# A change to a kernel

A Trainium2 kernel in raw Bass. Each change is traced through the code before it is run; then its result is given, and at the end why.

## The inputs

From the reference program:

~~~python
kernel_name = 'mk_early_fusion_d2_tok_img1024_r4_2afa81'
~~~

The reference program's inputs, by name, type and shape:

~~~text
x: float32 [8, 256, 256, 1]
txt: float32 [8, 32, 256]
L0_tok_Wa: float32 [1024, 1]
L0_tok_ba: float32 [1]
L0_tok_Wd1: float32 [3072, 3]
L0_tok_bd1: float32 [3]
L0_tok_Wd2: float32 [12288, 3]
L0_tok_bd2: float32 [3]
L0_tok_Wd3: float32 [49152, 3]
L0_tok_bd3: float32 [3]
L0_attn_Wq: float32 [256, 256]
L0_attn_bq: float32 [256]
L0_attn_Wk: float32 [256, 256]
L0_attn_bk: float32 [256]
L0_attn_Wv: float32 [256, 256]
L0_attn_bv: float32 [256]
L0_ffn_router_weight: float32 [8, 256]
L0_ffn_correction_bias: float32 [8]
L0_ffn_w_gate: float32 [8, 256, 128]
L0_ffn_w_up: float32 [8, 256, 128]
L0_ffn_w_down: float32 [8, 128, 256]
L0_ffn_sw_gate: float32 [256, 128]
L0_ffn_sw_up: float32 [256, 128]
L0_ffn_sw_down: float32 [128, 256]
L1_attn_Wq: float32 [256, 256]
L1_attn_bq: float32 [256]
L1_attn_Wk: float32 [64, 256]
L1_attn_bk: float32 [64]
L1_attn_Wv: float32 [64, 256]
L1_attn_bv: float32 [64]
L1_attn_Wo: float32 [256, 256]
L1_attn_bo: float32 [256]
L1_ffn_gate_w: float32 [8, 256]
L1_ffn_lb_bias: float32 [8]
L1_ffn_expert_gate_w: float32 [8, 128, 256]
L1_ffn_expert_up_w: float32 [8, 128, 256]
L1_ffn_expert_down_w: float32 [8, 256, 128]
L1_ffn_shared_gate_w: float32 [256, 256]
L1_ffn_shared_up_w: float32 [256, 256]
L1_ffn_shared_down_w: float32 [256, 256]
~~~

## The kernel

This version passes the check below. Parts that the changes do not touch are left out, as marked.

~~~python
from contextlib import ExitStack
import concourse.bass as bass
from concourse import mybir
ALU = mybir.AluOpType
ACT = mybir.ActivationFunctionType
AX_X = mybir.AxisListType.X
F32 = mybir.dt.float32
F32R = mybir.dt.float32r
ds = bass.ds
P = 128
IMGS = 8
RG = P // IMGS
SIDE = 256
D = 256
KC = D // P
ROWS = SIDE // RG
TXT_T = 2
NT = ROWS + TXT_T
TOK = NT * P
POS = TOK // IMGS
GT = 3
NG = NT // GT
GW = GT * P
REST = NT - GT
NPW = 4
NE = 8
LN_EPS = 1e-5
BIG = 3.0e38
NGQ, HPG, HD = 4, 4, 16
HQ = HPG * POS
KT = 96
NKT = POS // KT
CW = 384
NCH = NGQ * NKT * (HQ // CW)
NU = NCH // 2
NRA, NRB = 4, 5
NQB = 3
NS = NGQ * HQ // P
TILE, MROW = 64, 48
NSH = NS // 2
NAV = NGQ * NKT
NCK = (3 * (RG * SIDE // 2 // 2 + RG * SIDE // 4 // 4 + RG * SIDE // 8 // 8) + RG * SIDE // 8 // 8) // P
WT_C = NCK * 3 * RG + RG + RG
WCOLS = {0: (9 * KC * P, 9 * KC * P, 9 * D), 1: (10 * KC * P, 10 * KC * P, 10 * D)}
def wait(eng, sem, value):
    if isinstance(value, int) and value <= 0:
        return
    eng.wait_ge(sem, value)
class Own:
    def __init__(self, eng, sem):
        self.eng, self.sem, self.n, self.base = eng, sem, 0, 0
    def __call__(self, ins):
        ins.then_inc(self.sem, 1)
        self.n += 1
    def settle(self):
        self.eng.wait_ge(self.sem, self.base + self.n)
    def loop(self, lo, hi, per, body):
        start = self.base + self.n
        with self.eng.Fori(lo, hi) as i:
            self.base, self.n = start + (i - lo) * per, 0
            body(i)
            assert self.n == per, (self.n, per)
        self.base, self.n = start + (hi - lo) * per, 0
def build(nc, A, out):
# ... lines 65 to 68 left out
    def at(name, shape, dt, off):
        size = 4
        for n in shape[1:]:
            size *= n
        assert off % 32 == 0 and off + size <= end, (name, off, size, end)
        return nc.alloc_sbuf_tensor_at(name, shape, dt, offset=off)
    def keep(name, shape, dt=F32):
        size = 4
        for n in shape[1:]:
            size *= n
        t = at(name, shape, dt, top[0])
        top[0] += (size + 31) // 32 * 32
        return t
    h = keep("h", [P, NT, D])
    xTh = keep("xTh", [P, KC, TOK], F32R)
# ... lines 84 to 107 left out
    def seq(name, shape, dt=F32, cur=o):
        size = 4
        for n in shape[1:]:
            size *= n
        t = at(name, shape, dt, cur[0])
        cur[0] += (size + 31) // 32 * 32
        return t
    NLV = 3
# ... lines 116 to 141 left out
    FW = 3 * 10 * D * 4
# ... lines 143 to 155 left out
    PT = seq("PT", [P, GT, P], cur=wk)
# ... lines 157 to 168 left out
    def w_part(t, L, part):
        ne = 9 + L
        a = sum(WCOLS[L][:part])
        v = t[:, a:a + WCOLS[L][part]]
        return v.rearrange("p (e k i) -> p e k i", e=ne, k=KC) if part < 2 else v.rearrange("p (e d) -> p e d", e=ne)
# ... lines 174 to 188 left out
    QS = [seq(f"QS{p}", [P, NGQ // 2 * HQ], F32R, cur=k1) for p in range(NQB)]
    KS = [seq(f"KS{p}", [P, NGQ // 2 * POS], F32R, cur=k1) for p in range(NQB)]
    PR = seq("PR", [P, (NRA + NRB) * 3, CW], cur=k1)
    VA = [seq(f"VA{p}", [P, NKT, NGQ, 32], cur=k1) for p in range(2)]
# ... lines 193 to 195 left out
    MX = seq("MX", [P, 2, P], cur=k1)
# ... lines 197 to 200 left out
    SW = NGQ * HPG * POS // P
# ... lines 202 to 216 left out
    PS = ctx.enter_context(nc.psum_tensor("PS", [P, 8, 512], F32))
    scrH = nc.dram_tensor("scrH", (IMGS, P, 3, POS), F32, kind="Internal").ap()
    scrL = nc.dram_tensor("scrL", (IMGS, P, 3, POS), F32, kind="Internal").ap()
    scrS = nc.dram_tensor("scrS", (IMGS, HPG, NGQ, POS), F32, kind="Internal").ap()
    scrR = nc.dram_tensor("scrR", (IMGS, HPG, NGQ, POS), F32, kind="Internal").ap()
    scrM = nc.dram_tensor("scrM", (IMGS, 2, NS, P), F32, kind="Internal").ap()
    S = {}
    def sem(name):
        if name not in S:
            S[name] = ctx.enter_context(nc.semaphore(name))
        return S[name]
# ... lines 228 to 247 left out
    block = ctx.enter_context(nc.Block())
    def group_ps(bank):
        return PS[:, bank:bank + 2, :].rearrange("p b (t c) -> p (b t) c", t=2)[:, 0:GT, :]
    def img(t, i):
        return t.rearrange("p (j c) -> p j c", j=NT)[:, :, ds(i * RG, RG)]
    def stack_in(eng, i, a):
        eng.wait_ge(s["e_out"], 32 * (i + 1))
        wait(eng, s["e_st"], (i - 2) * NU)
        for n, src in enumerate((scrH, scrH, scrL)):
            r = TILE * a + n * HD
            eng.dma_start(QS[i % NQB][r:r + HD, :].bitcast(F32).rearrange("d (h q) -> d h q", h=8),
                         src[i, :, a, :].rearrange("(h d) q -> d h q", d=HD)).then_inc(s[f"e_in{a + 2 * (i % 2)}"], 16)
        for n, src in enumerate((scrH, scrL, scrH)):
            r = TILE * a + n * HD
            eng.dma_start(KS[i % NQB][r:r + HD, :].bitcast(F32).rearrange("d (g q) -> d g q", g=2),
                         src[i, a * 2 * HD:(a + 1) * 2 * HD, 2, :].rearrange("(g d) q -> d g q", d=HD)).then_inc(s[f"e_in{a + 2 * (i % 2)}"], 16)
# ... lines 264 to 287 left out
        def minus_ones(p):
            for a in range(2):
                r = TILE * a + MROW
                sp.dma_start(KS[p][r:r + 2, :].bitcast(F32), neg1[:, :]).then_inc(s["d_wo"], 16)
        def stack_out(i):
            sp.wait_ge(s["e_split"], 3 * (i + 1))
            sp.dma_start(scrH[i], qh[:, :, :].bitcast(F32)).then_inc(s["e_out"], 16)
            sp.dma_start(scrL[i], ql[:, :, :].bitcast(F32)).then_inc(s["e_out"], 16)
        def max_out(i, b):
            sp.wait_ge(s["e_msplit"], 2 * i + b + 1)
            for n, src in enumerate((Mh, Ml)):
                sp.dma_start(scrM[i, n, b * NSH:(b + 1) * NSH], src[:, b].bitcast(F32)).then_inc(s["e_mout"], 16)
        def max_in(i, b):
            sp.wait_ge(s["e_mout"], 32 * (2 * i + b + 1))
            for a in range(2):
                r, c = TILE * a + MROW, b * NSH + a * (NSH // 2)
                sp.dma_start(QS[i % NQB][r:r + 2, b * HQ:(b + 1) * HQ].bitcast(F32),
                             scrM[i, :, c:c + NSH // 2].rearrange("n c r -> n (c r)")).then_inc(s[f"e_min{b}"], 16)
# ... lines 306 to 313 left out
        for it in range(1, IMGS + 2):
# ... lines 315 to 346 left out
        def l0(i):
            pool.wait_ge(s["b_aqk"], 2 * i + 1)
            wait(pool, s["b_d2"], i)
            nc.gpsimd.tensor_tensor(qs[:, :], qsq[:, 0], qsq[:, 1], ALU.add)
            pool.wait_ge(s["b_aqk"], 2 * i + 2)
            nc.gpsimd.tensor_tensor(ks[:, :], ksq[:, 0], ksq[:, 1], ALU.add).then_inc(s["b_qs"], 1)
            pool.wait_ge(s["b_xn"], i + 1)
            for t in range(GT):
                nc.gpsimd.tensor_tensor(h[:, ds(i * GT + t, 1), :].squeeze(1), h[:, ds(i * GT + t, 1), :].squeeze(1), bv0[:, :], ALU.add).then_inc(s["b_hb"], 1)
            pool.wait_ge(s["w_hi0"], i + 1)
            nc.gpsimd.tensor_tensor(W_l[0][:, ds(i * n0, n0)], W_raw[0][:, ds(i * n0, n0)], W_h[0][:, ds(i * n0, n0)].bitcast(F32), ALU.subtract).then_inc(s["w_split0"], 1)
# ... lines 358 to 365 left out
        def low_halves(i):
            for m in range(3):
                pool.wait_ge(s["e_hi3"], 3 * i + m + 1)
                if m == 0:
                    wait(pool, s["e_out"], 32 * i)
                nc.gpsimd.tensor_tensor(ql[:, m], qf[i % 2][:, m], qh[:, m].bitcast(F32), ALU.subtract).then_inc(s["e_split"], 1)
# ... lines 372 to 386 left out
        def divide(i):
            pool.wait_ge(s["e_rb"], 16 * 2 * HPG * (i + 1))
            nc.gpsimd.tensor_tensor(recb[:, :, :], yr[i % 3][:, :, :], recb[:, :, :], ALU.mult).then_inc(s["e_y"], 1)
            pool.wait_ge(s["e_y"], i + 1)
            for q in range(NGQ // 2):
                nc.gpsimd.tensor_tensor(img(yT[:, q, :], i), recb[:, 2 * q, :].rearrange("p (j c) -> p j c", j=NT),
                                        recb[:, 2 * q + 1, :].rearrange("p (j c) -> p j c", j=NT), ALU.add).then_inc(s["e_yt"], 1)
        for it in range(1, IMGS + 3):
# ... lines 395 to 408 left out
    def _(act):
        A_ = nc.scalar.activation
# ... lines 411 to 426 left out
        def std(a, n):
            roots[0] += 1
            act.wait_ge(s["var_ready"], roots[0])
            A_(rstd[:, a:a + n], mt[:, 0, a:a + n], ACT.Sqrt).then_inc(s["std_ready"], 1)
        std(0, GT)
        n0 = sum(WCOLS[0]) // NG
        def ln_hi(i):
            act.wait_ge(s["b_T"], i + 1)
            wait(act, s["b_v"], i)
            A_(xwh[:, :, :].rearrange("p k (t c) -> p t k c", t=GT), group_ps(2).rearrange("p t (k c) -> p t k c", k=KC), ACT.Copy).then_inc(s["b_hi"], 1)
        def l0(i, prev, cur, nxt):
# ... lines 438 to 441 left out
            if prev:
                act.wait_ge(s["b_pt"], i)
                wait(act, s["b_av"], i - 1)
                A_(PT[:, :, :], PS[:, 7, 0:GW].rearrange("p (t c) -> p t c", t=GT), ACT.Copy).then_inc(s["b_ptev"], 1)
            if cur:
                act.wait_ge(s["b_dqk"], 2 * i + 2)
# ... lines 448 to 470 left out
        std(0, REST)
        def high(c, g, bank):
            act.wait_ge(s[f"{c}_T"], g + 1)
            A_(xTh[:, :, ds(g * GW, GW)].rearrange("p k (t c) -> p t k c", t=GT), group_ps(bank).rearrange("p t (k c) -> p t k c", k=KC), ACT.Copy).then_inc(s[f"{c}_hi"], 1)
        def logits(L, g, b, bank):
            act.wait_ge(s[f"f{L}_lg"], g + 1)
            A_(lgT[:, b], PS[0:NE, bank, 0:GW], ACT.Copy).then_inc(s[f"f{L}_lgT"], 1)
        def prep(c, off, L=None):
            for g in range(NG):
                high(c, g, g % 2 * 2 + off)
                if g == 1:
                    std(REST, GT)
                if L is not None and g:
                    logits(L, g - 1, (g - 1) % 2, 6)
            if L is not None:
                logits(L, NG - 1, 1, 6)
        def sigmoid(L, bank):
            if L == 0:
                act.wait_ge(s["f0_lgt"], NG)
                A_(sc[:, :, :], PS[:, bank, 0:NT * NE].rearrange("p (j e) -> p j e", e=NE), ACT.Sigmoid).then_inc(s["f0_sig"], 1)
            else:
                act.wait_ge(s["f1_lraw"], 1)
                A_(sc[:, :, :], sc[:, :, :], ACT.Sigmoid).then_inc(s["f1_sig"], 1)
        def experts(L, gu):
            ne = 9 + L
            def body(r):
                for k in range(gu * ne):
                    n = r * (gu * ne) + k
                    b = k % 2
                    act.wait_ge(s[f"f{L}_gu"], n + 1)
                    A_(sg[:, b], PS[:, b, 0:GW], ACT.Silu).then_inc(s[f"f{L}_silu"], 1)
                    act.wait_ge(s[f"f{L}_mul"], n + 1)
                    wait(act, s[f"f{L}_dn"], n - 1)
                    A_(ah[:, b], aa[:, b], ACT.Copy).then_inc(s[f"f{L}_ah"], 1)
            turns = NG // gu
            body(0)
            with act.Fori(1, turns) as r:
                body(r)
# ... lines 509 to 515 left out
        def ring_free(G, ring, a):
            if G >= ring:
                act.wait_ge(s["e_avt"], values_done(G - ring, a))
        def high_part(i, m):
            act.wait_ge(s["e_prev"], 3 * i + m + 1)
            if m == 0:
                wait(act, s["e_out"], 32 * i)
            A_(qh[:, m], qf[i % 2][:, m], ACT.Copy).then_inc(s["e_hi3"], 1)
        def turn(it):
            for U in range(NU):
                for k, n in y_at(U - 1):
                    if live(it, k):
                        y_raw(it - k, n)
                if U - 1 == VT_U and live(it, 1):
                    i = it - 1
                    if i == 0:
                        act.wait_ge(s["e_const"], 3)
                    act.wait_ge(s["e_vt"], i + 1)
                    wait(act, s["e_avt"], (i - 1) * NAV)
                    for kt in range(NKT):
                        ins = A_(VA[i % 2][0:KT, kt, :, :].rearrange("p (a x) (b d) -> p a (x b) d", x=2, b=2)[:, :, 0:4:3, :],
                                 PS[0:KT, 7, kt * P + 64:kt * P + P].rearrange("p (a b d) -> p a b d", a=2, b=2), ACT.Copy)
                    ins.then_inc(s["e_va"], 1)
                if live(it, 2):
                    i = it - 2
                    act.wait_ge(s["e_st"], i * NU + U + 1)
                    G = (i * NU + U) // 3
                    if U % 3 == 0:
                        ring_free(G, NRA, 0)
                        ring_free(G, NRB, 1)
                    ca, cb = ring_at(G, 0) + U % 3, ring_at(G, 1) + U % 3
                    b = 2 * (U % 2)
                    A_(PR[0:KT, ca:cb + 1:cb - ca, :], PS[0:KT, b:b + 2, 0:CW], ACT.Exp).then_inc(s["e_exp"], 1)
                if U - 1 in PR_U and live(it, -1) and it > 0:
                    high_part(it + 1, PR_U.index(U - 1))
                if live(it, 3) and not last_image(it - 3):
                    i = it - 3
                    if U in SUM_U:
                        b = SUM_U.index(U)
                        act.wait_ge(s["e_yr"], NGQ * (i + 1))
                        r = 0 if b else HD
                        act.dma_start(scrS[i, :, b::2], yr[i % 3][r:P:32, b::2, :]).then_inc(s["e_so"], 16)
                    if U == SM_U:
                        act.wait_ge(s["e_so"], 32 * (i + 1))
                        wait(act, s["e_rec"], i)
                        act.dma_start(sm[:, :], scrS[i].rearrange("h g q -> (h g q)").rearrange("(p c) -> p c", c=SW)).then_inc(s["e_sums"], 16)
                    if U == RO_U:
                        act.wait_ge(s["e_rec"], i + 1)
                        act.dma_start(scrR[i].rearrange("h g q -> (h g q)").rearrange("(p c) -> p c", c=SW), rec[:, :]).then_inc(s["e_ro"], 16)
                if live(it, 4) and not last_image(it - 4) and U in RB_U and it < IMGS + 2:
                    inverses_in(it - 4, RB_U.index(U))
            if it == IMGS + 1:
                for n in range(len(RB_U)):
                    inverses_in(IMGS - 2, n)
        def inverses_in(i, n):
            hh, b = divmod(n, 2)
            if n == 0:
                act.wait_ge(s["e_ro"], 16 * (i + 1))
                wait(act, s["e_yt"], NGQ // 2 * i)
            r = 32 * hh + HD * b
            act.dma_start(recb[r:r + HD, b::2, :], scrR[i, hh, b::2].unsqueeze(0).broadcast_to([HD, NGQ // 2, POS])).then_inc(s["e_rb"], 16)
        def y_raw(i, n):
            act.wait_ge(s["e_avt"], NAV * i + NKT * (n + 1))
            wait(act, s["e_y"], i - 2)
            A_(yr[i % 3][:, Y_G[n]], PS[:, 6, 0:POS], ACT.Copy).then_inc(s["e_yr"], 1)
        for m in range(3):
            high_part(0, m)
# ... lines 583 to 585 left out
        for it in range(1, IMGS + 3):
# ... lines 587 to 602 left out
    def _(dve):
        V = nc.vector
# ... lines 605 to 619 left out
        def invert(a, n):
            roots[0] += 1
            dve.wait_ge(s["std_ready"], roots[0])
            own(V.reciprocal(rstd[:, a:a + n], rstd[:, a:a + n]))
            own.settle()
        src = x_in[:, :, :]
        for n in range(NLV):
            sv4 = src.rearrange("p r (c t) -> p r c t", t=2)
            for a in range(2 if n == 0 else 1):
                z = slice(a * ROWS // 2, (a + 1) * ROWS // 2) if n == 0 else slice(None)
                if n == 0:
                    dve.wait_ge(s[f"d_x{a}"], 16)
# ... lines 632 to 639 left out
            if n == NLV - 1:
                V.tensor_tensor(app[n], lv[:, :, 0, :], lv[:, :, 1, :], ALU.add).then_inc(s["t_det"], 1)
            else:
                own(V.tensor_tensor(app[n], lv[:, :, 0, :], lv[:, :, 1, :], ALU.add))
                own.settle()
# ... lines 645 to 674 left out
        for n in (2, 1, 0):
# ... lines 676 to 679 left out
            own(V.scalar_tensor_tensor(out=lv[:, :, 0, :], in0=det[n][:, 0], scalar=wts[:, c:c + 1], in1=u, op0=ALU.mult, op1=ALU.add))
            own(V.scalar_tensor_tensor(out=lv[:, :, 1, :], in0=det[n][:, 0], scalar=wts[:, c:c + 1], in1=u, op0=ALU.mult, op1=ALU.subtract, reverse1=True))
            dve.wait_ge(s["dsc_ready"], 3 - n)
            own(V.scalar_tensor_tensor(out=hv[:, :, 0, :], in0=det[n][:, 1], scalar=wts[:, c + 1:c + 2], in1=dsc[n][:, :, :], op0=ALU.mult, op1=ALU.add))
            own(V.scalar_tensor_tensor(out=hv[:, :, 1, :], in0=det[n][:, 1], scalar=wts[:, c + 1:c + 2], in1=dsc[n][:, :, :], op0=ALU.mult, op1=ALU.subtract))
            own.settle()
            dst = app[n - 1][:, :, :] if n else h[:, 0:ROWS, :]
            dv = dst.rearrange("p r (c t) -> p r c t", t=2)
            own(V.tensor_tensor(dv[:, :, :, 0], lo[n][:, :, :], hi[n][:, :, :], ALU.add))
# ... lines 689 to 692 left out
        def bn(j, tile):
            return V.bn_stats(stats[:, ds(j, 1), :].squeeze(1), tile)
        for j in range(GT):
            own(bn(j, h[:, j, :]))
        own.settle()
        moments(0, GT)
        def normalise(dst, j):
            return V.tensor_scalar(dst, h[:, ds(j, 1), :].squeeze(1), mv[:, ds(j, 1), 0:1].squeeze(1),
                                   rstd[:, ds(j, 1)], ALU.subtract, ALU.mult)
        def xn_group(i):
            wait(dve, s["b_T"], i)
            for t in range(GT):
                ins = normalise(xn[:, t], i * GT + t)
            ins.then_inc(s["b_xn"], 1)
        def ln_lo(i):
            dve.wait_ge(s["b_hi"], i + 1)
            V.tensor_tensor(xwl[:, :, :].rearrange("p k (t c) -> p t k c", t=GT), group_ps(2).rearrange("p t (k c) -> p t k c", k=KC),
                            xwh[:, :, :].rearrange("p k (t c) -> p t k c", t=GT).bitcast(F32), ALU.subtract).then_inc(s["b_x"], 1)
        def l0(i, prev, cur, nxt):
            if nxt:
                xn_group(i + 1)
            if cur:
                dve.wait_ge(s["b_qk"], i + 1)
                wait(dve, s["b_d2"], i)
                for m in range(2):
                    ins = V.tensor_scalar(qT[:, m], PS[:, m, 0:GW], bqk0[:, m:m + 1], None, ALU.add)
                ins.then_inc(s["b_dqk"], 1)
                for m in range(2):
                    ins = V.tensor_scalar(km2[:, m], PS[:, 2 + m, 0:GW], bqk0[:, 2 + m:3 + m], -2.0, ALU.add, ALU.mult)
                ins.then_inc(s["b_dqk"], 1)
            if prev:
# ... lines 724 to 762 left out
        invert(GT, REST)
        l0(0, False, True, True)
        own.loop(1, NG - 1, 1 + 3 * GT + 1, lambda i: l0(i, True, True, True))
        l0(NG - 1, True, True, False)
        own.settle()
        moments(0, REST)
        def xn_(c, g, buf):
            for t in range(GT):
                ins = normalise(buf[:, t], g * GT + t)
            ins.then_inc(s[f"{c}_xn"], 1)
        def low(c, g, bank):
            dve.wait_ge(s[f"{c}_hi"], g + 1)
            V.tensor_tensor(xTl[:, :, ds(g * GW, GW)].rearrange("p k (t c) -> p t k c", t=GT), group_ps(bank).rearrange("p t (k c) -> p t k c", k=KC),
                            xTh[:, :, ds(g * GW, GW)].rearrange("p k (t c) -> p t k c", t=GT).bitcast(F32), ALU.subtract).then_inc(s[f"{c}_lo"], 1)
        def prep(c, buf, off):
            for g in range(NG):
                low(c, g, g % 2 * 2 + off)
                if g + 2 == NG - 1:
                    invert(REST, GT)
                if g + 2 < NG:
                    xn_(c, g + 2, buf[:, g % 2])
        def bias_logits():
            dve.wait_ge(s["f1_lgt"], NG)
            V.tensor_tensor(sc[:, :, :], PS[:, 7, 0:NT * NE].rearrange("p (j e) -> p j e", e=NE),
                            lb1[:, :].unsqueeze(1).broadcast_to([P, NT, NE]), ALU.add).then_inc(s["f1_lraw"], 1)
        def compare(L):
            if L == 0:
# ... lines 790 to 813 left out
                key = sv
            else:
                dve.wait_ge(s["f1_sig"], 1)
                key = sc
# ... lines 818 to 822 left out
        def weigh(L):
# ... lines 824 to 836 left out
            if L == 0:
                own(V.tensor_tensor(cmb[:, :, 0:NE], t3[:, :, :], rcp, ALU.mult))
                own.settle()
                return
            own(V.tensor_tensor(sv[:, :, :], t3[:, :, :], rcp, ALU.mult))
            own.settle()
# ... lines 843 to 846 left out
        def average():
            dve.wait_ge(s["f1_sum"], 1)
            own(V.tensor_scalar(t1[:, 0, :], PS[:, 7, 0:NE], 1.0, None, ALU.max))
            own.settle()
            own(V.reciprocal(t1[:, 1, :], t1[:, 0, :]))
            own.settle()
            own(V.tensor_tensor(t1[:, 2, :], PS[:, 7, NE:2 * NE], t1[:, 1, :], ALU.mult))
            own.settle()
            own(V.tensor_tensor(cmb[:, :, 0:NE], t2[:, :, :], t1[:, 2:3, :].broadcast_to([P, NT, NE]), ALU.mult))
            own.settle()
        def experts(L, gu, before_last=None):
            ne = 9 + L
            per = gu * ne
            def gated(n, k):
                b = k % 2
                dve.wait_ge(s[f"f{L}_silu"], n + 1)
                wait(dve, s[f"f{L}_ah"], n - 1)
                V.tensor_tensor(aa[:, b], sg[:, b], PS[:, 2 + b, 0:GW], ALU.mult).then_inc(s[f"f{L}_mul"], 1)
            def low(n, k):
                b = k % 2
                dve.wait_ge(s[f"f{L}_ah"], n + 1)
                wait(dve, s[f"f{L}_dn"], n - 1)
                V.tensor_tensor(al[:, b], aa[:, b], ah[:, b].bitcast(F32), ALU.subtract).then_inc(s[f"f{L}_al"], 1)
            def tile_stats(n, g, t):
                dve.wait_ge(s["f0_acc"], n + 1 - t)
                bn(g * GT + t, h[:, ds(g * GT + t, 1), :].squeeze(1)).then_inc(s["f0_st"], 1)
            def accumulate(n, g, e, k):
                b = 4 + 2 * (k % 2)
                dve.wait_ge(s[f"f{L}_dn"], n + 1)
                wait(dve, s[f"f{L}_acc"], n)
                for t in range(GT):
                    hj = h[:, ds(g * GT + t, 1), :].squeeze(1)
                    ins = V.scalar_tensor_tensor(out=hj, in0=PS[:, b + t // 2, (t % 2) * D:(t % 2) * D + D],
                                                 scalar=cmb[:, ds(g * GT + t, 1), e:e + 1].squeeze(1), in1=hj, op0=ALU.mult, op1=ALU.add)
                ins.then_inc(s[f"f{L}_acc"], 1)
            def body(r, first=False):
                for k in range(per):
                    n = r * per + k
                    if first and k == 0:
                        compare(L)
                    gated(n, k)
                    if first and k == 1 and L == 1:
                        average()
                    low(n, k)
                    if first and k == 0:
                        weigh(L)
                    g = r * gu + (k - 1) // ne
                    if not first or k >= 1:
                        accumulate(n - 1, g, (k - 1) % ne, (k - 1) % per)
                    if L == 0 and (k - 1) % ne < GT and (not first or k >= 1 + ne):
                        tile_stats(n - 2, g - 1, (k - 1) % ne)
            assert per % 2 == 0
            body(0, True)
            with dve.Fori(1, NG // gu) as r:
                body(r)
            if before_last is not None:
                before_last()
            accumulate(NG * ne - 1, NG - 1, ne - 1, per - 1)
            dve.wait_ge(s[f"f{L}_acc"], NG * ne)
        def ahead(c, buf):
            invert(0, REST)
            xn_(c, 0, buf[:, 0])
            xn_(c, 1, buf[:, 1])
        ahead("c", xnc)
        l0(NG, True, False, False)
        own.settle()
        moments(REST, GT)
        prep("c", xnc, 2)
        def before_last():
            dve.wait_ge(s["f0_st"], REST)
            moments(0, REST)
            ahead("e", xn1)
# ... lines 919 to 924 left out
        def query_rows(i, m):
            dve.wait_ge(s["e_pr"], 3 * i + m + 1)
            wait(dve, s["e_split"], 3 * (i - 1))
            if m == 2:
                wait(dve, s["e_vt"], i - 1)
            V.tensor_scalar(qf[i % 2][:, m], PS[:, project_bank(i, m), 0:POS], bq1[:, m:m + 1], (0.25, 0.25, 1.0)[m], ALU.add, ALU.mult).then_inc(s["e_prev"], 1)
        def turn(it):
            for U in range(NU):
                k, c = s_at(U)
                if live(it, k):
                    i, hf = it - k, c // (NSH // 2)
                    dve.wait_ge(s["e_s"], NSH * i + c + 1)
                    if i == 0 and c == 0:
                        dve.wait_ge(s["e_const"], 2)
                    if c % (NSH // 2) == 0:
                        wait(dve, s["e_mT"], 2 * i - 1 + hf)
                    b, z = max_bank(it, c), c % (NSH // 2)
                    V.tensor_reduce(MX[:, hf, z:z + NSH // 2 + 1:NSH // 2], PS[:, b:b + 2, 0:POS], AX_X, ALU.max).then_inc(s["e_mx"], 1)
                if U in PR_U and live(it, -1) and it > 0:
                    query_rows(it + 1, PR_U.index(U))
                for i, b in maxima_at(it, U):
                    dve.wait_ge(s["e_mT"], 2 * i + b + 1)
                    wait(dve, s["e_mout"], 32 * (2 * i + b - 1))
                    own(V.tensor_copy(Mh[:, b], PS[0:NSH, 7, 0:P]))
                    own.settle()
                    V.tensor_tensor(Ml[:, b], PS[0:NSH, 7, 0:P], Mh[:, b].bitcast(F32), ALU.subtract).then_inc(s["e_msplit"], 1)
                if U == REC_U and live(it, 3) and not last_image(it - 3):
                    i = it - 3
                    dve.wait_ge(s["e_sums"], 16 * (i + 1))
                    wait(dve, s["e_ro"], 16 * i)
                    V.reciprocal(rec[:, :], sm[:, :]).then_inc(s["e_rec"], 1)
                for n in last_at(it, U):
                    g = Y_G[n]
                    b = (qf[0][:, 0], qf[0][:, 1], qf[0][:, 2], qf[1][:, 0])[g]
                    if n == 0:
                        dve.wait_ge(s["e_split"], 3 * IMGS)
                    dve.wait_ge(s["e_sb"], n + 1)
                    own(V.reciprocal(b, PS[:, 7, 0:POS]))
                    own.settle()
                    dve.wait_ge(s["e_yr"], NGQ * (IMGS - 1) + n + 1)
                    V.scalar_tensor_tensor(out=b, in0=yr[(IMGS - 1) % 3][:, g], scalar=halves[:, g % 2:g % 2 + 1], in1=b, op0=ALU.mult, op1=ALU.mult)\
                        .then_inc(s["e_yl"], 1)
                    if g % 2:
                        a = (qf[0][:, 0], qf[0][:, 2])[g // 2]
                        dve.wait_ge(s["e_yl"], n + 1 + g // 2)
                        V.tensor_tensor(img(yT[:, g // 2, :], IMGS - 1), a.rearrange("p (j c) -> p j c", j=NT), b.rearrange("p (j c) -> p j c", j=NT), ALU.add)\
                            .then_inc(s["e_yl"], 1)
        for m in range(6):
            query_rows(m // 3, m % 3)
        for it in range(1, IMGS + 3):
# ... lines 975 to 977 left out
        def residual(g):
            z = slice(g * GT, g * GT + GT)
            dve.wait_ge(s["g_wo"], g + 1)
            V.tensor_tensor(h[:, z, :], group_ps(2 * (g % 3)), h[:, z, :], ALU.add).then_inc(s["g_res"], 1)
            dve.wait_ge(s["g_res"], g + 1)
            for t in range(GT):
                own(bn(g * GT + t, h[:, g * GT + t, :]))
        def low_weights(c):
            z = slice(c * n1, c * n1 + n1)
            dve.wait_ge(s["w_hi1"], c + 1)
            V.tensor_tensor(W_l[1][:, z], W_raw[1][:, z], W_h[1][:, z].bitcast(F32), ALU.subtract).then_inc(s["w_split1"], 1)
        def ready_rows(g):
            wait(dve, s["p_T"], g - 1)
            xn_("p", g, xnp[:, g % 2])
# ... lines 992 to 1008 left out
    def _(pe):
        M = nc.tensor.matmul
        def split3(out_, pairs, start=True, stop=True):
            n = len(pairs)
            for c, (wh, wl, xh, xl) in enumerate(pairs):
                M(out_, wh, xh, start=(start and c == 0), stop=False)
                M(out_, wl, xh, start=False, stop=False)
                ins = M(out_, wh, xl, start=False, stop=(stop and c == n - 1))
            return ins
        def warm_up(n):
            for _ in range(n):
                M(PS[:, 6, 0:GW].rearrange("p (t c) -> p t c", t=GT), ones[:, :], same_img[:, :].unsqueeze(1).broadcast_to([P, GT, P]), start=True, stop=True)
        def det_transposes(j):
            pe.wait_ge(s["t_det"], (1, 1, 2, 2, 3, 3, 5, 10)[j])
            wait(pe, s["t_ev"], j - 5)
            flat = [det[n][:, :, :, :].rearrange("p b r c -> p (b r c)") for n in range(NLV)]
            n0, n1 = sizes[0] // P, sizes[1] // P
            for c in range(4 * j, 4 * j + 4):
                at_ = flat[0][:, c * P:c * P + P] if c < n0 else flat[1][:, (c - n0) * P:(c - n0) * P + P] if c < n0 + n1 \
                    else flat[2][:, (c - n0 - n1) * P:(c - n0 - n1) * P + P]
                ins = nc.tensor.transpose(PS[:, j % 6, c % 4 * P:c % 4 * P + P], at_, ident[:, :])
            ins.then_inc(s["t_T"], 1)
        def det_dots(j):
            pe.wait_ge(s["t_ev"], j + 1)
            n0, n1 = sizes[0] // P, sizes[1] // P
            for c in range(4 * j, 4 * j + 4):
                a, first, last = (96, 0, n0 - 1) if c < n0 else (48, n0, n0 + n1 - 1) if c < n0 + n1 else (0, n0 + n1, n0 + n1 + 1)
                ins = M(PS[:, 6, a:a + 48], detT[:, c * P:c * P + P], wT[:, c * 48:c * 48 + 48], start=(c == first), stop=(c == last))
            if j == NCK // 4 - 1:
                ins = M(PS[:, 6, 144:144 + RG], detT[:, (NCK - 1) * P:NCK * P], wT[:, NCK * 48:NCK * 48 + RG], start=True, stop=True)
                ins.then_inc(s["t_acc"], 1)
        pe.wait_ge(s["d_const"], 16 * 5)
# ... lines 1041 to 1050 left out
        pe.wait_ge(s["dots_ready"], 1)
        M(PS[:, 7, 0:10], same_img[:, :], lg[:, :], start=True, stop=True).then_inc(s["dots_sum"], 1)
        def transposes(i):
            pe.wait_ge(s["b_xn"], i + 1)
            wait(pe, s["b_dqk"], 2 * i)
            for t in range(GT):
                for k in range(KC):
                    c = (t % 2) * D + k * P
                    ins = nc.tensor.transpose(PS[:, 2 + t // 2, c:c + P], xn[:, t, k * P:k * P + P], ident[:, :])
            ins.then_inc(s["b_T"], 1)
        def l0(i, prev, cur, nxt):
            if cur:
                pe.wait_ge(s["b_x"], i + 1)
                wait(pe, s["b_res"], i - 1)
                for m in range(4):
                    c = (m % 2) * P
                    ins = split3(PS[:, m, 0:GW], [(qkv_h[:, m // 2, k, c:c + P], qkv_l[:, m // 2, k, c:c + P], xwh[:, k], xwl[:, k]) for k in range(KC)])
                ins.then_inc(s["b_qk"], 1)
            if prev:
# ... lines 1070 to 1079 left out
            if prev:
# ... lines 1081 to 1084 left out
                for t in range(GT):
                    ins = M(PS[:, t // 2, (t % 2) * D:(t % 2) * D + D], PT[:, t], v_sb[:, t], start=True, stop=True)
                ins.then_inc(s["b_av"], 1)
            if nxt:
                transposes(i + 1)
            if cur:
                pe.wait_ge(s["b_qs"], i + 1)
                wait(pe, s["b_dm"], i)
                for t in range(GT):
                    o_ = PS[:, 6, t * P:t * P + P]
                    c = slice(t * P, t * P + P)
                    M(o_, ones[:, :], ks[:, c], start=True, stop=False)
                    M(o_, qs[:, c], ones[:, :], start=False, stop=False)
                    M(o_, qT[:, 0, c], km2[:, 0, c], start=False, stop=False)
                    ins = M(o_, qT[:, 1, c], km2[:, 1, c], start=False, stop=True)
                ins.then_inc(s["b_d2"], 1)
        pe.wait_ge(s["qkv_split"], 1)
# ... lines 1102 to 1104 left out
        transposes(0)
        l0(0, False, True, True)
        l0(1, True, True, True)
        with pe.Fori(2, NG - 1) as i:
            l0(i, True, True, True)
        l0(NG - 1, True, True, False)
        l0(NG, True, False, False)
        def transpose_group(c, g, buf, bank):
            pe.wait_ge(s[f"{c}_xn"], g + 1)
            for t in range(GT):
                for k in range(KC):
                    at_ = (t % 2) * D + k * P
                    ins = nc.tensor.transpose(PS[:, bank + t // 2, at_:at_ + P], buf[:, t, k * P:k * P + P], ident[:, :])
            ins.then_inc(s[f"{c}_T"], 1)
        def router(L, c, g, bank):
            pe.wait_ge(s[f"{c}_lo"], g + 1)
            pe.wait_ge(s[f"{c}_hi"], g + 1)
            wait(pe, s[f"f{L}_lgT"], g)
            split3(PS[0:NE, bank, 0:GW], [(rwh[L][:, k], rwl[L][:, k], xTh[:, k, ds(g * GW, GW)], xTl[:, k, ds(g * GW, GW)]) for k in range(KC)])\
                .then_inc(s[f"f{L}_lg"], 1)
        def router_back(L, g, b, bank):
            pe.wait_ge(s[f"f{L}_lgT"], g + 1)
            for t in range(GT):
                c = (g * GT + t) * NE
                ins = nc.tensor.transpose(PS[:, bank, c:c + NE], lgT[:, b, t * P:t * P + P], ident[0:NE, 0:NE])
            ins.then_inc(s[f"f{L}_lgt"], 1)
        def prep(c, buf, off, L=None):
            def two(r, first=False):
                for b in range(2):
                    g = 2 * r + b
                    if not first:
                        pe.wait_ge(s[f"{c}_lo"], g - 1)
                    transpose_group(c, g, buf[:, b], 2 * b + off)
                    if L is not None and not (first and b == 0):
                        router(L, c, g - 1, 6)
                    if L is not None and not first:
                        router_back(L, g - 2, b, 7)
            two(0, True)
            if L is None:
                with pe.Fori(1, NG // 2) as r:
                    two(r)
            else:
                for r in range(1, NG // 2):
                    two(r)
                router(L, c, NG - 1, 6)
                router_back(L, NG - 2, 0, 7)
                router_back(L, NG - 1, 1, 7)
        def experts(L, gu):
            ne = 9 + L
            per = gu * ne
            Gh, Gl = w_part(W_h[L], L, 0), w_part(W_l[L], L, 0)
            Uh, Ul = w_part(W_h[L], L, 1), w_part(W_l[L], L, 1)
            Dh, Dl = w_part(W_h[L], L, 2), w_part(W_l[L], L, 2)
            def gate_up(n, g, e, k):
                b = k % 2
                wait(pe, s[f"f{L}_mul"], n - 1)
                xs = [(xTh[:, c, ds(g * GW, GW)], xTl[:, c, ds(g * GW, GW)]) for c in range(KC)]
                split3(PS[:, b, 0:GW], [(Gh[:, e, c], Gl[:, e, c], *xs[c]) for c in range(KC)])
                split3(PS[:, 2 + b, 0:GW], [(Uh[:, e, c], Ul[:, e, c], *xs[c]) for c in range(KC)]).then_inc(s[f"f{L}_gu"], 1)
            def down(n, e, k):
                b = k % 2
                pe.wait_ge(s[f"f{L}_al"], n + 1)
                wait(pe, s[f"f{L}_acc"], n - 1)
                for t in range(GT):
                    c = slice(t * P, t * P + P)
                    ins = split3(PS[:, 4 + 2 * b + t // 2, (t % 2) * D:(t % 2) * D + D], [(ah[:, b, c], al[:, b, c], Dh[:, e], Dl[:, e])])
                ins.then_inc(s[f"f{L}_dn"], 1)
            def body(r, first=False):
                for k in range(per):
                    n = r * per + k
                    gate_up(n, r * gu + k // ne, k % ne, k)
                    if L == 1 and first and k == 2:
                        pe.wait_ge(s["f1_tot"], 1)
                        M(PS[:, 7, 0:2 * NE], ones[:, :], tot[:, :], start=True, stop=True).then_inc(s["f1_sum"], 1)
                    if not first or k >= 1:
                        down(n - 1, (k - 1) % ne, (k - 1) % per)
            body(0, True)
            with pe.Fori(1, NG // gu) as r:
                body(r)
            down(NG * ne - 1, ne - 1, per - 1)
        pe.wait_ge(s["rw_split0"], 2)
        prep("c", xnc, 2, 0)
        pe.wait_ge(s["w_split0"], NG)
        experts(0, 2)
        prep("e", xn1, 0)
        last = [None]
        def wait_misc():
            if last[0] is not None:
                wait(pe, s[last[0][0]], last[0][1])
        def project(i, m):
            bank = project_bank(i, m)
            if i > 1:
                wait_misc()
                last[0] = ("e_prev", 3 * i + m + 1)
            split3(PS[:, bank, 0:POS].rearrange("p (j c) -> p j c", j=NT),
                   [(a1h[:, k, m * P:m * P + P], a1l[:, k, m * P:m * P + P], img(xTh[:, k, :], i), img(xTl[:, k, :], i)) for k in range(KC)]).then_inc(s["e_pr"], 1)
        def scores(i, U):
            g, kt, cc = U // 9, U % 9 // 3, U % 3
            for a in range(2):
                r = slice(TILE * a, TILE * a + MROW + 2)
                ins = M(PS[0:KT, 2 * (U % 2) + a, 0:CW], KS[i % NQB][r, g * POS + kt * KT:g * POS + kt * KT + KT],
                        QS[i % NQB][r, g * HQ + cc * CW:g * HQ + cc * CW + CW], start=True, stop=True, tile_position=(TILE * a, 0))
            ins.then_inc(s["e_st"], 1)
        def row_scores(i, c, bank):
            g = c // (NSH // 2)
            for a in range(2):
                r = slice(TILE * a, TILE * a + MROW)
                ins = M(PS[:, bank + a, 0:POS], QS[i % NQB][r, c * P:c * P + P], KS[i % NQB][r, g * POS:g * POS + POS],
                        start=True, stop=True, tile_position=(TILE * a, 0))
            ins.then_inc(s["e_s"], 1)
        def values(i, n, kt):
            half, a = n // 2, n % 2
            G = i * NU // 3 + half * NKT + kt
            pe.wait_ge(s["e_exp"], 3 * G + 3)
            if n == 0 and kt == 0:
                pe.wait_ge(s["e_va"], i + 1)
                pe.wait_ge(s["e_const"], 4)
            if kt == 0:
                wait(pe, s["e_yr"], NGQ * i + n)
            c0 = ring_at(G, a)
            for hh in range(HPG):
                ins = M(PS[32 * hh:32 * hh + 32, 6, 0:POS], VA[i % 2][:, kt, Y_G[n], :],
                        PR[:, c0:c0 + 3, :].rearrange("p c w -> p (c w)")[:, hh * POS:hh * POS + POS],
                        start=(kt == 0), stop=(kt == NKT - 1), tile_position=(0, 32 * hh))
            ins.then_inc(s["e_avt"], 1)
        def keep_busy(n):
            for _ in range(n):
                M(PS[:, 6, POS:512], xTh[:, 0, 0:P], xTh[:, 1, 0:512 - POS], start=True, stop=True)
        def turn(it):
            for U in range(NU):
                keep_busy(busy_at(it, U))
                if live(it, 2):
                    i = it - 2
                    if U == 0:
                        pe.wait_ge(s["e_min0"], 32 * (i + 1))
                        if it == 2:
                            pe.wait_ge(s["d_wo"], 16 * (1 + 2 * NQB))
                            pe.wait_ge(s["e_mx"], NSH + S_LEAD)
                    if U == NU // 2:
                        pe.wait_ge(s["e_min1"], 32 * (i + 1))
                    wait(pe, s["e_exp"], i * NU + U - 1)
                    scores(i, U)
                k, c = s_at(U)
                if live(it, k):
                    i = it - k
                    if c == 0:
                        for a in range(2):
                            pe.wait_ge(s[f"e_in{a + 2 * (i % 2)}"], 16 * 6 * (i // 2 + 1))
                        if i == 0:
                            pe.wait_ge(s["e_prev"], 6)
                    wait(pe, s["e_mx"], NSH * i + c - (1 if early(it) else 0))
                    row_scores(i, c, max_bank(it, c))
                for k, n, kt in av_at(U):
                    if live(it, k):
                        values(it - k, n, kt)
                if U in PR_U and live(it, -1) and it > 0:
                    project(it + 1, PR_U.index(U))
                if U == VT_U and live(it, 1):
                    pe.wait_ge(s["e_prev"], 3 * it)
                    wait_misc()
                    for kt in range(NKT):
                        ins = nc.tensor.transpose(PS[0:KT, 7, kt * P:kt * P + P], qf[(it - 1) % 2][:, 2, kt * KT:kt * KT + KT], ident[:, :])
                    ins.then_inc(s["e_vt"], 1)
                    last[0] = ("e_va", it)
                for n in last_at(it, U):
                    pe.wait_ge(s["e_yr"], NGQ * (IMGS - 1) + n + 1)
                    if n:
                        pe.wait_ge(s["e_yl"], n)
                    else:
                        wait_misc()
                    M(PS[:, 7, 0:POS], spread[:, Y_G[n] % 2], yr[(IMGS - 1) % 3][:, Y_G[n]], start=True, stop=True).then_inc(s["e_sb"], 1)
                for i, b in maxima_at(it, U):
                    pe.wait_ge(s["e_mx"], NSH * i + NSH // 2 * (b + 1))
                    wait_misc()
                    nc.tensor.transpose(PS[:, 7, 0:P], MX[:, b], ident[:, :]).then_inc(s["e_mT"], 1)
                    last[0] = ("e_msplit", 2 * i + b + 1)
        pe.wait_ge(s["e_a1"], 1)
        pe.wait_ge(s["e_lo"], NG)
        pe.wait_ge(s["e_hi"], NG)
        for m in range(6):
            project(m // 3, m % 3)
        pe.wait_ge(s["e_prev"], 6)
        warm_up(WARM)
        last[0] = ("e_prev", 6)
        for it in range(1, IMGS + 3):
            turn(it)
        warm_up(3)
        pe.wait_ge(s["e_yt"], NGQ // 2 * (IMGS - 1))
        pe.wait_ge(s["e_yl"], NGQ + 2)
        def out_project(g):
            wait(pe, s["g_res"], g - 2)
            for t in range(GT):
                j = g * GT + t
                b = 2 * (g % 3) + t // 2
                for q in range(NGQ // 2):
                    ins = M(PS[:, b, (t % 2) * D:(t % 2) * D + D], yT[:, q, j * P:j * P + P], wo[:, q, :], start=(q == 0), stop=(q == NGQ // 2 - 1))
            ins.then_inc(s["g_wo"], 1)
        def late_transposes(g):
            if g < 3:
                pe.wait_ge(s["g_res"], NG)
            else:
                pe.wait_ge(s["p_lo"], g - 2)
            transpose_group("p", g, xnp[:, g % 2], 2 * (g % 3))
        for g in range(NG):
            out_project(g)
        warm_up(WARM_P)
        late_transposes(0)
        late_transposes(1)
        for g in range(NG):
            router(1, "p", g, 6)
            if g + 2 < NG:
                late_transposes(g + 2)
            if g:
                router_back(1, g - 1, (g - 1) % 2, 7)
        router_back(1, NG - 1, 1, 7)
        pe.wait_ge(s["w_split1"], NG)
        experts(1, 3)
    ctx.close()
PR_U = [7, 12, 16]
VT_U = 8
MT_U = [11, 3]
SUM_U, SM_U, REC_U, RO_U, RB_U = [9, 10], 14, 16, 17, list(range(4, 12))
WARM_P = 12
S_LEAD = -2
WARM = 16
Y_G = [0, 2, 1, 3]
AV_U = [9, 10, 11, 13, 14, 15, 18, 19, 20, 22, 23, 24]
def s_at(U):
    c = S_LEAD + U
    return (1, c) if c >= 0 else (2, c + NSH)
def maxima_at(it, U):
    return [(it - 1 - b, b) for b in range(2) if MT_U[b] == U and live(it, 1 + b)]
def busy_at(it, U):
    if it == 1 or (it == 2 and U < AV_U[0]):
        return 4
    return 0
def av_at(U):
    return [(k, m // NKT, m % NKT) for k in (3, 2) for m in range(NAV) if AV_U[m] == U + (k - 2) * NU]
def y_at(U):
    return [(k, n) for k, n, kt in av_at(U) if kt == NKT - 1]
def ring_at(G, a):
    return 3 * (NRA + G % NRB if a else G % NRA)
def values_done(G, a):
    i, z = divmod(G, 2 * NKT)
    return i * NAV + z // NKT * 2 * NKT + a * NKT + z % NKT + 1
def last_image(i):
    return i == IMGS - 1
def last_at(it, U):
    if it < IMGS + 1:
        return []
    return [n for k in (2, 3) if last_image(it - k) for kk, n in y_at(U - 2) if kk == k]
def early(it):
    return it < 2
def max_bank(it, c):
    return (4, 0)[c % 2] if early(it) else 4
def project_bank(i, m):
    return ((2, 3, 7), (4, 5, 6))[i][m] if i < 2 else 7
def live(it, back):
    return 0 <= it - back < IMGS
def kernel(x, txt, L0_tok_Wa, L0_tok_ba, L0_tok_Wd1, L0_tok_bd1, L0_tok_Wd2, L0_tok_bd2, L0_tok_Wd3, L0_tok_bd3,
           L0_attn_Wq, L0_attn_bq, L0_attn_Wk, L0_attn_bk, L0_attn_Wv, L0_attn_bv,
           L0_ffn_router_weight, L0_ffn_correction_bias, L0_ffn_w_gate, L0_ffn_w_up, L0_ffn_w_down,
           L0_ffn_sw_gate, L0_ffn_sw_up, L0_ffn_sw_down,
           L1_attn_Wq, L1_attn_bq, L1_attn_Wk, L1_attn_bk, L1_attn_Wv, L1_attn_bv, L1_attn_Wo, L1_attn_bo,
           L1_ffn_gate_w, L1_ffn_lb_bias, L1_ffn_expert_gate_w, L1_ffn_expert_up_w, L1_ffn_expert_down_w,
           L1_ffn_shared_gate_w, L1_ffn_shared_up_w, L1_ffn_shared_down_w):
    import numpy as np
    import concourse.bacc as bacc
    from concourse.bass_utils import run_bass_kernel_spmd
    f = lambda a: np.asarray(a)
    arr = {}
    arr["x"] = f(x).reshape(P, ROWS, SIDE)
    arr["txt"] = f(txt).reshape(IMGS, TXT_T, RG, D).transpose(0, 2, 1, 3).reshape(P, TXT_T, D)
    parts = []
    for n, w in enumerate((L0_tok_Wd3, L0_tok_Wd2, L0_tok_Wd1)):
        r, c = ROWS >> (n + 1), SIDE >> (n + 1)
        parts.append(f(w).reshape(3, RG, r, c, 3).transpose(0, 2, 3, 4, 1).reshape(3 * r * c, 3 * RG))
    wa = f(L0_tok_Wa).reshape(RG, (ROWS // 8) * (SIDE // 8)).T
    half = wa.shape[0]
    parts.append(np.zeros((half, 3 * RG), np.float32))
    cols = np.concatenate(parts, 0).reshape(NCK, P, 3 * RG).transpose(1, 0, 2).reshape(P, -1)
# ... lines 1386 to 1396 left out
    def rows_in(w):
        return w.reshape(KC, P, w.shape[-1]).transpose(1, 0, 2)
    arr["qkv0"] = np.stack([rows_in(f(w).T) for w in (L0_attn_Wq, L0_attn_Wk, L0_attn_Wv)], 1)
    arr["bqk0"] = np.stack([f(L0_attn_bq)[:P], f(L0_attn_bq)[P:], f(L0_attn_bk)[:P], f(L0_attn_bk)[P:]], 1)
# ... lines 1401 to 1406 left out
    def ffn(gate, up, down):
        ge = lambda w: w.reshape(w.shape[0], KC, P, P).transpose(2, 0, 1, 3).reshape(P, -1)
        return np.concatenate([ge(gate), ge(up), down.transpose(1, 0, 2).reshape(P, -1)], 1)
    arr["w0"] = ffn(np.concatenate([f(L0_ffn_w_gate), f(L0_ffn_sw_gate)[None]]),
                    np.concatenate([f(L0_ffn_w_up), f(L0_ffn_sw_up)[None]]),
# ... lines 1412 to 1421 left out
    for name, a in arr.items():
        a = np.ascontiguousarray(a)
        ins["in_" + name] = a
        A[name] = nc.dram_tensor("in_" + name, a.shape, mybir.dt.from_np(a.dtype), kind="ExternalInput").ap()
    out = nc.dram_tensor("out_tokens", (P, NT, D), F32, kind="ExternalOutput").ap()
# ... lines 1427 to 1430 left out
    text = y[:, :, ROWS:].transpose(0, 2, 1, 3).reshape(IMGS, TXT_T * RG, D)
    return np.concatenate([image, text], 1)
~~~

## The check

Each version is built for the chip and then run in the instruction-level simulator with its race detector on. The run must end, and the outputs must be finite and agree with the reference within bounds. A version can fail by a data race, a semaphore race, a deadlock, NaN or inf, wrong values, a read of memory that it has not written, or a refusal by the build. The simulator fills memory that was never written with NaN and refuses most reads of bytes that still belong to an earlier tile.

## Change 1, to the kernel above

~~~diff
--- before.py
+++ after.py
@@ -1337,7 +1337,7 @@
 def busy_at(it, U):
     if it == 1 or (it == 2 and U < AV_U[0]):
         return 4
-    return 0
+    return 5 if U in (3, 8, 17) and it < IMGS + 2 else 0
 def av_at(U):
     return [(k, m // NKT, m % NKT) for k in (3, 2) for m in range(NAV) if AV_U[m] == U + (k - 2) * NU]
 def y_at(U):
~~~

### Trace

1. The only hunk is in `busy_at(it, U)`. The early window (`it == 1`, or `it == 2` with `U < 9`) still returns 4. Elsewhere it now returns 5 for U of 3, 8 or 17 while `it < IMGS + 2`, which is 10. Each count is a number of `keep_busy` matmuls, which write `PS[:, 6, POS:512]` from `xTh`. No semaphore is touched, and the calls open the PE turn for that U.

2. Constants. RG = 16, ROWS = 16, NT = 18, TOK = 2304, POS = 288, NKT = 3, NCH = 4·3·3 = 36, NU = 18, NAV = 12. The new matmuls write columns 288 to 511, 224 fp32, all 128 partitions of bank 6. The operand shapes are those already used in the early window, so legality is settled: one bank, 224 columns, F32R operands.

3. First new trips: `it == 2`, U = 17 (U = 3 and 8 fall in the early window there), then `it` from 3 to 9 at U = 3, 8, 17. Turn 10 is excluded by `it < IMGS + 2`.

4. Does a burst cut an accumulation? `values` writes columns 0:288 of bank 6 with `start=(kt == 0)`. A `start=True` matmul clears the written-bits of the whole bank over the quadrants it writes (the Trainium skill's PSUM page), so a burst inside a group would lose a partial sum. From `AV_U`, the groups run at U = 9, 10, 11 (n = 0), 13, 14, 15 (n = 1), then in the next turn 0, 1, 2 (n = 2) and 4, 5, 6 (n = 3). Bursts at 3, 8 and 17 fall between groups, and the next group restarts with `start=True`. Sums are intact.

5. Are columns 0:288 overwritten? No; the regions are disjoint, and clearing bits leaves data alone. The reader of the finished group therefore keeps correct bytes as far as addresses go.

6. Who else is on bank 6? ACT's `y_raw`: `A_(yr[i % 3][:, Y_G[n]], PS[:, 6, 0:POS], ACT.Copy)`, after `e_avt >= NAV * i + NKT * (n + 1)`. It covers all four quadrants, as the burst does. The PSUM page states that two engines on one bank and quadrant at once collide even at disjoint columns, so an ordering is needed between this read and the burst.

7. Ordering at U = 3, `it == 3`, image 0, n = 2. PE at U = 2 issues `values(0, 2, 2)`, whose last matmul raises `e_avt` to 9. No later branch in U = 2 acts: PR_U, VT_U, MT_U contain no 2, and `last_at` is empty. The next PE instruction is the burst at U = 3, since `keep_busy(busy_at(it, U))` precedes every wait of the turn. ACT's copy waits on that same `e_avt` 9. Both become eligible at the same point, and nothing makes PE wait for `e_yr` 3. The existing guard, `wait(pe, s["e_yr"], NGQ * i + n)`, sits in `values` at kt == 0, first reached at U = 4, after the burst.

8. Could an `e_exp` wait cover it? At U = 2, PE waited for `i * NU + 1` of image 1, meaning ACT finished U = 0. ACT's copy is at the head of its own U = 3, so that wait is too early.

9. U = 8: the group ends at U = 6, and ACT copies at the start of its U = 7. PE's last exp wait before the burst is at U = 7, for `i * NU + 6`, ACT finished through U = 5. The project at U = 7 waits only through `wait_misc`, on `e_msplit` or another bank 7 event, which does not name this copy. Unordered too. U = 17: the copy is at ACT's U = 16, while PE's wait at U = 16 is for `i * NU + 15`, through U = 14. Also open, including the first trip at `it == 2`.

10. Does the early window carry the same problem? There the bursts stop before U = 9 of turn 2, where the first `values` of image 0 starts; bank 6's earlier user, `project(1, 2)`, is drained by `pe.wait_ge(s["e_prev"], 6)`. No reader of bank 6 exists in that window, so the old condition is sound.

11. Hang? No wait or increment was added, so counts are unchanged. Operand reads of `xTh` have their writers finished, via `pe.wait_ge(s["e_hi"], NG)`. Values would be right apart from the collision.

12. Weighing: the bursts avoid the accumulation groups but run unordered against ACT's copy out of bank 6, most tightly at U = 3, where the copy and the burst are released by the same matmul. The forecast is a PSUM bank conflict reported by the race detector, ahead of any value comparison.

Verdict before the run: it fails with a data race (chance of passing: 9 in 100).

### Result

The version failed with a data race.

~~~text
PsumBankConflict: PSUM bank conflict (core 0): PE WRITE(PS) and the earlier Activation READ(PS) both use PSUM bank 6, partitions 0-31, and nothing orders them: the earlier instruction is Activation instruction #245 and engine PE is only synchronized with Activation instructions through #243.
Prior Instruction I-1152 : ACT Activation wait:S[e_avt]>=6 out=[dt.float32@yr0_155_set+576:[[1152, 128], [1, 288]]] in=[dt.float32@PS_set+3072:[[4096, 128], [1, 288]], 0, 1, 0] func=ActivationFunctionType.Copy  update:S[e_yr]++1
Current Instruction I-6767 :  PE Matmult out=[dt.float32@PS_set+3360:[[4096, 128], [1, 224]]] in=[dt.float32r@xTh_50_set+2304:[[4608, 128], [1, 224]], dt.float32r@xTh_50_set:[[4608, 128], [1, 128]]] start_tensor_calc=True stop_tensor_calc=True tile_size=(128, 128) tile_position=(0, 0) 
~~~

## Trying a fix

Step 9 found it. The message's ACT read, `e_avt` >= 6 into `yr0` at 576, is image 0, n = 1; the PE write at bank 6, column 288, is the burst at `it == 2`, U = 17. Each burst needs an `e_yr` wait, covering step 7's U = 3 too.

~~~diff
--- before.py
+++ after.py
@@ -1233,4 +1233,6 @@
         def turn(it):
             for U in range(NU):
+                if busy_at(it, U):
+                    wait(pe, s["e_yr"], NGQ * (it - 3) + sum(AV_U[m] < U + (k - 2) * NU for k in (3, 2) for m in range(NKT - 1, NAV, NKT)))
                 keep_busy(busy_at(it, U))
                 if live(it, 2):
~~~

The wait asks for 4(it-3)+3 at U = 3, 4(it-3)+4 at U = 8 and 4(it-2)+2 at U = 17: every copy of a closed group. Early bursts get zero or less and skip it. The same counts are already awaited one U later by `values`, and ACT reaches each copy without the held PE turn, so no deadlock is expected. The remaining risk is a left-out alias of `xTh`, likely absent, that the bursts would read late. Chance of passing: 86 in 100.

The patched version passed the check.

The pass confirms that the counts cover the late bursts without deadlock; the patched version was not run on a chip. The patch cures the fault and keeps all bursts; as PE issues in order, its later work in that U also comes after the copy. "Each burst needs an `e_yr` wait" is too wide: by step 10 the early ones need none, and they skip it. The remark on an alias of `xTh` guessed at left-out lines; the run showed no such fault.

## Why change 1 failed

The rule, from the PSUM page of the Trainium skill and the message, is bank × quadrant: disjoint columns do not help. Before the change `busy_at` returned 0 there, and the `e_yr` wait in `values` ordered PE's next write after the copy. That page measures a TensorE write against a ScalarE read as `PSUM_COLLISION`, with mostly wrong data for the colliding reader, so on a chip the copy is at risk whenever the two overlap in time.

The trace in hindsight. The forecast of the change was right, and steps 6 and 9 decided it. The message names the trip `it == 2`, U = 17, which step 9 included. Step 7's pair at U = 3 of `it == 3` is of the same kind, but the failing run stopped before reaching it. The patched version ran the bursts at U = 3, 8 and 17 behind `e_yr` waits and passed, so step 11's view that values would be right apart from the collision agrees with that run. No deciding step needed a left-out line.

To carry over. When filler matmuls are added to a PSUM bank, check that something orders each burst against every ACT or DVE access, read or write, to the same bank and quadrants, whether that access comes before the burst or after it; unused columns of the bank and gaps between accumulation groups do not supply that order.
